# A change to a kernel

A Trainium2 kernel in raw Bass for eight cores. Each change is traced through the code before it is run; then its result is given, and at the end why.

## The inputs

From the reference program:

~~~python
kernel_name = 'mk_seq_postln_d1_jaxref_1024_ce3937'
def setup_inputs(seed: int = 0):
    np.random.seed(seed)
    _w = jnp.asarray
    def _L0_attn_setup():
        import jax, jax.numpy as jnp
        import numpy as np
        HEADS = 16
        NUM_CHUNKS = 8
        key = jax.random.key(seed)
        ks = jax.random.split(key, 6)
        B, T, C = (4, 4096, 1024)
        s = 1.0 / np.sqrt(C)
        x = jax.random.normal(ks[0], (B, T, C), jnp.float32)
        Wqkv = jax.random.normal(ks[1], (3 * C, C), jnp.float32) * s
        Wout = jax.random.normal(ks[2], (C, C), jnp.float32) * s
        bout = jnp.zeros((C,), jnp.float32)
        Wl1 = jax.random.normal(ks[3], (64, 1), jnp.float32)
        bl1 = jnp.zeros((64,), jnp.float32)
        Wl2 = jax.random.normal(ks[4], (HEADS, 64), jnp.float32) * 0.125
        bl2 = jnp.zeros((HEADS,), jnp.float32)
        return dict(x=x, Wqkv=Wqkv, Wout=Wout, bout=bout, Wl1=Wl1, bl1=bl1, Wl2=Wl2, bl2=bl2)
    _L0_attn_in = _L0_attn_setup()
    def _L0_ffn_setup():
        import jax, jax.numpy as jnp
        import numpy as np
        E = 8
        key = jax.random.key(seed)
        k0, k1, k2, k3 = jax.random.split(key, 4)
        B, S, H, F = (4, 4096, 1024, 4096)
        x = jax.random.normal(k0, (B, S, H), jnp.float32)
        Wr = jax.random.normal(k1, (E, H), jnp.float32) * 0.02
        W1 = jax.random.normal(k2, (E, H, F), jnp.float32) * 0.02
        b1 = jnp.zeros((E, F), jnp.float32)
        W2 = jax.random.normal(k3, (E, F, H), jnp.float32) * 0.02
        b2 = jnp.zeros((E, H), jnp.float32)
        return {'x': x, 'Wr': Wr, 'W1': W1, 'b1': b1, 'W2': W2, 'b2': b2}
    _L0_ffn_in = _L0_ffn_setup()
    _d = {
        "L0_attn_x": _L0_attn_in["x"],
        "L0_attn_Wqkv": _L0_attn_in["Wqkv"],
        "L0_attn_Wout": _L0_attn_in["Wout"],
        "L0_attn_bout": _L0_attn_in["bout"],
        "L0_attn_Wl1": _L0_attn_in["Wl1"],
        "L0_attn_bl1": _L0_attn_in["bl1"],
        "L0_attn_Wl2": _L0_attn_in["Wl2"],
        "L0_attn_bl2": _L0_attn_in["bl2"],
        "L0_ffn_Wr": _L0_ffn_in["Wr"],
        "L0_ffn_W1": _L0_ffn_in["W1"],
        "L0_ffn_b1": _L0_ffn_in["b1"],
        "L0_ffn_W2": _L0_ffn_in["W2"],
        "L0_ffn_b2": _L0_ffn_in["b2"],
    }
    _x0 = _d["L0_attn_x"]
    _d["L0_attn_x"] = jax.random.normal(jax.random.fold_in(jax.random.key(seed), 1), (8, 2048, 1024), dtype=_x0.dtype)
    del _x0
    return _d
~~~

## The kernel

This version passes the check below. Parts that the changes do not touch are left out, as marked.

~~~python
import numpy as np
import ml_dtypes
import concourse.bass as bass
import concourse.mybir as mybir
from concourse.bass_utils import run_bass_kernel_spmd
F32 = mybir.dt.float32
BF16 = mybir.dt.bfloat16
I32 = mybir.dt.int32
AF = mybir.ActivationFunctionType
ALU = mybir.AluOpType
AX = mybir.AxisListType
T = 2048
C = 1024
H = 16
FF = 4096
NE = 8
EPS = 1e-5
MAGIC = 0x5F1FFFF9
K1 = 0.703952253
K2 = 2.38924456
NP = 32
NU = 64
NT = 16
HS = 68
SEM_NAMES = (
    "cst", "lc", "c_id", "bout_in", "b2_in", "pos", "iota", "logpos", "h1", "small",
    "lam_mm", "lam", "lam0", "lsplit", "c_sel", "warm", "x0c", "l0_mm", "l0_out", "v1_mm", "v1_out", "ln_set",
    "tr_mm", "tr_out", "b6_mm", "b6_out", "b7_mm", "b7_out", "sc_mm", "av_mm", "av_out",
    "mx", "ex", "rc", "psc", "xb", "bn", "mv", "lnv", "rs", "nw", "nrm", "nrmb",
    "h_mm", "gelu", "y_mm", "z2", "rt_mm", "rt_sb", "rtt_mm", "rsm", "rex", "p7", "nmr",
    "x1t0", "x1t1", "x1id", "xb2", "bn2", "mv2", "lnv2", "rs2", "nrm2",
) + tuple(f"wq{j}" for j in range(8)) + tuple(f"wk{j}" for j in range(8)) \
  + tuple(f"wv{n}" for n in range(4)) + tuple(f"wo{n}" for n in range(4)) \
  + tuple(f"xt{b}{n}" for b in range(2) for n in range(4)) \
  + tuple(f"xs{n}" for n in range(2)) \
  + tuple(f"xr_in{i}" for i in range(6)) + tuple(f"z_st{i}" for i in range(6)) \
  + tuple(f"w1img{i}" for i in range(4)) + tuple(f"w2img{i}" for i in range(8)) \
  + tuple(f"w1_in{i}" for i in range(4)) + tuple(f"w2_in{i}" for i in range(8)) \
  + tuple(f"x1_in{i}" for i in range(2)) + tuple(f"out{i}" for i in range(4))
WO_HS = [21 + 2 * w for w in range(16)] + [53, 57, 59, 61, 63, 64, 65, 66]
WO_BY_HS = {i: w for w, i in enumerate(WO_HS)}
LN1_HS = [WO_HS[2 * t + 1] + 1 for t in range(12)]
LN1_BY_HS = {i: t for t, i in enumerate(LN1_HS)}
Z1_STEP = {(i + 1) // 2: t for t, i in enumerate(LN1_HS[:11])}
X1_DMA = 9
X1_STEP = {(i + 1) // 2 + 1: t for t, i in enumerate(LN1_HS[:X1_DMA])}
X1_BY_HS = {66: 9, 67: 10}
SLOT = [(t + 2) % 6 for t in range(NT)]
TURN = [SLOT[:t].count(SLOT[t]) for t in range(NT)]
def x_chunk_at(i):
    s, r = divmod(i - 2, 16)
    return (s + 1, r // 2) if 1 <= s <= 2 and r in (0, 2, 4, 6) else None
TR_USERS = []
B6_USERS = []
B7_USERS = []
for i in range(HS):
    g, odd = divmod(i, 2)
    if i >= 4:
        TR_USERS.append(("t", i - 4))
    if not odd:
        if g < NP:
            B6_USERS.append(("q", g))
            B7_USERS += [("l", g), ("k", g)] if g else [("k", g)]
    else:
        if g == 0:
            B6_USERS.append(("v", 0))
        if 0 < g < NP - 1:
            B6_USERS.append(("v", g + 1))
    if i in WO_BY_HS:
        B7_USERS.append(("wo", WO_BY_HS[i]))
    if i in X1_BY_HS:
        TR_USERS.append(("x1", X1_BY_HS[i]))
B7_USERS += [("wo", w) for w in range(24, 32)]
TR_USERS += [("x1", t) for t in range(11, 16)]
TR_AT = {b: n + 1 for n, b in enumerate(TR_USERS)}
B6_AT = {b: n + 1 for n, b in enumerate(B6_USERS)}
B7_AT = {b: n + 1 for n, b in enumerate(B7_USERS)}
def build_nc():
    nc = bass.Bass("TRN2", target_bir_lowering=False, dynamic_dma_scratch_size=16384)
    x_d = nc.dram_tensor("x", [T, C], F32, kind="ExternalInput")
    xt_d = nc.dram_tensor("xt", [4, 128, 4096], F32, kind="ExternalInput")
    wqk_d = nc.dram_tensor("wqk", [16, 128, 1024], F32, kind="ExternalInput")
    wv_d = nc.dram_tensor("wv", [4, 128, 2048], F32, kind="ExternalInput")
    wo_d = nc.dram_tensor("wo", [4, 128, 2048], F32, kind="ExternalInput")
    bout_d = nc.dram_tensor("bout", [C], F32, kind="ExternalInput")
    cst_d = nc.dram_tensor("cst", [128, 160], F32, kind="ExternalInput")
    lc_d = nc.dram_tensor("lc", [128, 88], F32, kind="ExternalInput")
    w1_d = nc.dram_tensor("w1", [C, FF], F32, kind="ExternalInput")
    w2_d = nc.dram_tensor("w2", [FF, C], F32, kind="ExternalInput")
    b2_d = nc.dram_tensor("b2", [C], F32, kind="ExternalInput")
    out_d = nc.dram_tensor("out", [T, C], F32, kind="ExternalOutput")
    w1img_d = nc.dram_tensor("w1img", [128, 32768], BF16, kind="Internal")
    w2img_d = nc.dram_tensor("w2img", [128, 32768], BF16, kind="Internal")
    z1_d = nc.dram_tensor("z1d", [T, C], F32, kind="Internal")
# ... lines 95 to 100 left out
    A = nc.alloc_sbuf_tensor
# ... lines 102 to 141 left out
    x1bf = at("x1bf", [128, 2048], BF16, offset=a_w2 + 28672)
    woT = at("woT", [128, 8192], BF16, offset=a_w2 + 32768)
    aoT = at("aoT", [128, 8192], BF16, offset=a_w2 + 49152)
    xring = at("xring", [128, 4096], F32, offset=a_w1f)
# ... lines 146 to 152 left out
    sc_ps = nc.alloc_psum_tensor("sc_ps", [128, 2048], F32)
    tr_ps = nc.alloc_psum_tensor("tr_ps", [128, 1024], BF16)
    av_ps = nc.alloc_psum_tensor("av_ps", [128, 512], F32)
    b6_ps = nc.alloc_psum_tensor("b6_ps", [128, 512], F32)
    b7_ps = nc.alloc_psum_tensor("b7_ps", [128, 512], F32)
    y_ps = (tr_ps[:, :].bitcast(F32), av_ps[:, :], b6_ps[:, :], b7_ps[:, :])
    sem = {s: nc.alloc_semaphore(name=s) for s in SEM_NAMES}
    def ap(t, row, np_, p0, c0, *dims):
        return bass.AP(t, p0 * row + c0, [[row, np_], *[list(d) for d in dims]])
    def xa(t, jh=None):
        buf, o = (xring, SLOT[t] * 1024) if SLOT[t] < 4 else (xres, (SLOT[t] - 4) * 1024)
        if jh is None:
            return buf[:, o:o + 1024]
        return buf[:, o + jh * 512:o + jh * 512 + 512]
    def xf(t, jh=None):
        o = (t % 2) * 1024
        if jh is None:
            return xres[:, o:o + 1024]
        return xres[:, o + jh * 512:o + jh * 512 + 512]
    def rows(d, t):
        return bass.AP(d, t * 128 * 1024, [[1024, 128], [1, 1024]])
    W1_PLACE = (2, 0, 1)
    def w1_at(f, cc):
        fb, f8 = divmod(f, 8)
        if fb == 3:
            return w1f[:, cc * 1024 + f8 * 128:cc * 1024 + f8 * 128 + 128]
        o = W1_PLACE[fb] * 8192 + cc * 1024 + f8 * 128
        return w1r[:, o:o + 128]
    W2_PLACE = (0, 1, 2, 4, 5, 6, 7, 3)
    def w2_at(f, jh):
        o = W2_PLACE[f // 4] * 4096 + (f % 4) * 1024 + jh * 512
        return w2sb[:, o:o + 512]
    def sync_program(e):
# ... lines 186 to 190 left out
        for step in range(36):
            if step == 31:
                e.wait_ge(sem["b6_mm"], B6_AT[("v", 31)])
                w1_load(e, 0)
            if step == 5:
                e.wait_ge(sem["x0c"], 2)
            if 5 <= step < 11:
                e.wait_ge(sem["b7_out"], B7_AT[("k", step)])
                if step == 7:
                    e.dma_start(bbc[:, :], bass.AP(bout_d, 0, [[0, 128], [1, 1024]])).then_inc(sem["bout_in"], 16)
# ... lines 201 to 207 left out
            if step == 31:
                e.wait_ge(sem["b7_mm"], B7_AT[("k", 31)])
                w1_load(e, 1)
                w1_load(e, 2)
# ... lines 212 to 218 left out
        z1_store(e, 14)
        e.wait_ge(sem["b7_mm"], B7_AT[("wo", 31)])
        for n in range(3, 7):
            w2_load(e, n)
        z1_store(e, 15)
        e.wait_ge(sem["xb"], 16)
        e.dma_start(bbc[:, :], bass.AP(b2_d, 0, [[0, 128], [1, 1024]])).then_inc(sem["b2_in"], 16)
        e.wait_ge(sem["tr_mm"], TR_AT[("x1", 15)])
        w2_load(e, 7)
        for t in range(2):
# ... lines 229 to 239 left out
                e.dma_start(xf(t), rows(z1_d, t + 2)).then_inc(sem[f"x1_in{t % 2}"], 16)
        for n in range(4):
            e.wait_ge(sem[f"out{n}"], 128)
        e.nop()
    def xs_load(e, n):
        e.dma_start(xring[:, n * 1024:n * 1024 + 1024],
                    bass.AP(xt_d, n * 1024, [[4096, 128], [1, 1024]])).then_inc(sem[f"xs{n}"], 16)
    def x1_dma(e, t):
        s, tt = divmod(t, 4)
        e.wait_ge(sem["nrm"], t + 1)
        e.dma_start_transpose(ap(x1T, 16384, 128, 0, s * 4096 + tt * 128, (512, 8), (1, 128)),
                              x1bf[:, (t % 2) * 1024:(t % 2) * 1024 + 1024]).then_inc(sem[f"x1t{t % 2}"], 16)
    def w1_load(e, fb):
        e.wait_ge(sem[f"w1img{fb}"], 128)
        e.dma_start(w1r[:, W1_PLACE[fb] * 8192:W1_PLACE[fb] * 8192 + 8192],
                    bass.AP(w1img_d, fb * 8192, [[32768, 128], [1, 8192]])).then_inc(sem[f"w1_in{fb}"], 16)
    def z1_store(e, t):
        e.wait_ge(sem["b7_out"], B7_AT[("wo", 2 * t + 1)])
        e.dma_start(rows(z1_d, t), xa(t)).then_inc(sem[f"z_st{SLOT[t]}"], 16)
    def xa_load(e, t):
        if t >= 6:
            e.wait_ge(sem["nrm"], t - 5)
            e.wait_ge(sem[f"z_st{SLOT[t]}"], 16 * TURN[t])
        e.dma_start(xa(t), rows(x_d, t)).then_inc(sem[f"xr_in{SLOT[t]}"], 16)
    def w2_load(e, n):
        e.wait_ge(sem[f"w2img{n}"], 64)
        e.dma_start(w2sb[:, W2_PLACE[n] * 4096:W2_PLACE[n] * 4096 + 4096],
                    bass.AP(w2img_d, n * 4096, [[32768, 128], [1, 4096]])).then_inc(sem[f"w2_in{n}"], 16)
    def xt_load(e, s, n):
        o = (s % 2) * 4096 + n * 1024
        e.dma_start(xT[:, o:o + 1024], bass.AP(xt_d, s * 128 * 4096 + n * 1024, [[4096, 128], [1, 1024]])).then_inc(
            sem[f"xt{s % 2}{n}"], 16)
    def wq_load(e, j):
        e.dma_start(wqkvT[:, j * 1024:j * 1024 + 1024], bass.AP(wqk_d, j * 128 * 1024, [[1024, 128], [1, 1024]])).then_inc(
            sem[f"wq{j}"], 16)
    def wk_load(e, j):
        e.dma_start(wqkvT[:, (8 + j) * 1024:(8 + j) * 1024 + 1024],
                    bass.AP(wqk_d, (8 + j) * 128 * 1024, [[1024, 128], [1, 1024]])).then_inc(sem[f"wk{j}"], 16)
    def wv_load(e, n):
        e.dma_start(wqkvT[:, 16384 + n * 2048:16384 + n * 2048 + 2048],
                    bass.AP(wv_d, n * 128 * 2048, [[2048, 128], [1, 2048]])).then_inc(sem[f"wv{n}"], 16)
    def wo_load(e, n):
        e.dma_start(woT[:, n * 2048:n * 2048 + 2048],
                    bass.AP(wo_d, n * 128 * 2048, [[2048, 128], [1, 2048]])).then_inc(sem[f"wo{n}"], 16)
    def gpsimd_program(e):
        wq_load(e, 0)
# ... lines 286 to 297 left out
        wv_load(e, 2)
        wv_load(e, 3)
        for j in range(4, 8):
            wq_load(e, j)
            wk_load(e, j)
        for n in range(4):
            xt_load(e, 1, n)
        for n in range(4):
            wo_load(e, n)
        for i in range(HS):
            g, odd = divmod(i, 2)
            u = i - 2
            if x_chunk_at(i) is not None:
                s, n = x_chunk_at(i)
                if n == 0:
                    e.wait_ge(sem["b6_mm"], B6_AT[("q", 8 * (s - 2) + 7)])
                    e.wait_ge(sem["b7_mm"], B7_AT[("k", 8 * (s - 2) + 7)])
                xt_load(e, s, n)
            if i in LN1_BY_HS:
                nmr_1(e, LN1_BY_HS[i])
            if 14 <= i < 66:
                image_dma(e, i - 14)
            if 0 <= u < NU:
                e.wait_ge(sem["rc"], u + 1)
                for j in range(4):
                    q = pex[:, (u % 4) * 1024 + j * 256:(u % 4) * 1024 + j * 256 + 256]
                    k = e.tensor_scalar(q, q, rr[:, (u % 2) * 4 + j:(u % 2) * 4 + j + 1], 1.0, ALU.mult, ALU.mult)
                k.then_inc(sem["psc"], 1)
            if i >= 17 and i % 4 == 1:
                add_bout(e, (i - 17) // 4)
        for t in range(13, 16):
            add_bout(e, t)
        e.wait_ge(sem["b7_out"], B7_AT[("k", 31)])
        e.wait_ge(sem["tr_mm"], TR_AT[("t", 63)])
        e.wait_ge(sem["av_mm"], 32)
        for f in range(12):
            e.dma_start(w2sb[:, f * 1024:f * 1024 + 1024],
                        bass.AP(w2_d, f * 128 * C, [[C, 128], [1, 1024]])).then_inc(sem[f"w2_in{f // 4}"], 16)
        for t in range(12, 16):
            nmr_1(e, t)
    def nmr_1(e, t):
        if t < 12:
            e.wait_ge(sem["rs"], t + 1)
        else:
            e.wait_ge(sem["nw"], 9 * (t - 11))
        e.tensor_scalar(nmr[:, t:t + 1], mv[:, 2 * t:2 * t + 1], rstd[:, t:t + 1], -1.0, ALU.mult, ALU.mult).then_inc(sem["nmr"], 1)
    def image_dma(e, n):
        if n < 32:
            fb, cc = divmod(n, 8)
            e.dma_start(bass.AP(w1img_d, fb * 8192 + cc * 1024, [[32768, 128], [1, 1024]]),
                        bass.AP(w1_d, cc * 128 * FF + fb * 1024, [[FF, 128], [1, 1024]])).then_inc(sem[f"w1img{fb}"], 16)
        else:
            f = n - 20
            e.dma_start(bass.AP(w2img_d, f * 1024, [[32768, 128], [1, 1024]]),
                        bass.AP(w2_d, f * 128 * C, [[C, 128], [1, 1024]])).then_inc(sem[f"w2img{f // 4}"], 16)
    def add_bout(e, t):
        if t == 0:
            e.wait_ge(sem["bout_in"], 16)
        e.wait_ge(sem[f"xr_in{SLOT[t]}"], 16 * (TURN[t] + 1))
        e.tensor_tensor(xa(t), xa(t), bbc[:, :], ALU.add).then_inc(sem["xb"], 1)
    def tensor_program(e):
        def mm(out, lhsT, rhs, start, stop):
            return e.matmul(out, lhsT, rhs, start=start, stop=stop, skip_group_check=True)
        def tr_bank(unit):
            if TR_AT[unit] > 1:
                e.wait_ge(sem["tr_out"], TR_AT[unit] - 1)
        def b6_bank(unit):
            if B6_AT[unit] > 1:
                e.wait_ge(sem["b6_out"], B6_AT[unit] - 1)
        def b7_bank(unit):
            if B7_AT[unit] > 1:
                e.wait_ge(sem["b7_out"], B7_AT[unit] - 1)
        def eight(dst, src):
            for cc in range(8):
                i = e.transpose(dst[:, cc * 128:cc * 128 + 128], src(cc), identbf[:, :])
            return i
        def x1_transpose(t):
            tr_bank(("x1", t))
            if t < 12:
                e.wait_ge(sem["nrm"], t + 1)
            else:
                e.wait_ge(sem["nrmb"], t - 11)
            o = (t % 2) * 1024
            eight(tr_ps, lambda cc: x1bf[:, o + cc * 128:o + cc * 128 + 128]).then_inc(sem["tr_mm"], 1)
        def xt_ready(s, n):
            e.wait_ge(sem[f"xt{s % 2}{n}"], 16 * (s // 2 + (1 if s % 2 or n >= 2 else 0)))
        def xT_at(s, cc, c0, n):
            o = (s % 2) * 4096 + cc * 512 + c0
            return xT[:, o:o + n]
        def q_unit(g):
            s, p = divmod(g, 8)
            b6_bank(("q", g))
            if s == 0:
                e.wait_ge(sem[f"wq{p}"], 16)
            for cc in range(8):
                if s and p == 0 and cc % 2 == 0:
                    xt_ready(s, cc // 2)
                i = mm(b6_ps[:, :], wqkvT[:, p * 1024 + cc * 128:p * 1024 + cc * 128 + 128], xT_at(s, cc, 0, 512), cc == 0, cc == 7)
            i.then_inc(sem["b6_mm"], 1)
        def zeros(n):
            for _ in range(n):
                mm(av_ps[:, :], pex[:, 512:640], pex[:, 0:512], True, True)
        def first_qk():
            def q(*ccs):
                for cc in ccs:
                    i = mm(b6_ps[:, :], wqkvT[:, cc * 128:cc * 128 + 128], xT_at(0, cc, 0, 512), cc == 0, cc == 7)
                return i
            def k(*ccs):
                for cc in ccs:
                    i = mm(b7_ps[:, :], wqkvT[:, 8192 + cc * 128:8192 + cc * 128 + 128], xT_at(0, cc, 0, 512), cc == 0, cc == 7)
                return i
            e.wait_ge(sem["warm"], 1)
# ... lines 410 to 425 left out
            xt_ready(0, 3)
            q(6, 7).then_inc(sem["b6_mm"], 1)
            k(6, 7).then_inc(sem["b7_mm"], 1)
            e.wait_ge(sem["c_sel"], 16)
            e.wait_ge(sem["lsplit"], 5)
            mm(av_ps[:, :], sel[:, 0:128], lamq[:, 0:512], True, True).then_inc(sem["l0_mm"], 1)
        def k_unit(g):
            s, p = divmod(g, 8)
            b7_bank(("k", g))
            if s == 0:
                e.wait_ge(sem[f"wk{p}"], 16)
            for cc in range(8):
                o = (8 + p) * 1024 + cc * 128
                i = mm(b7_ps[:, :], wqkvT[:, o:o + 128], xT_at(s, cc, 0, 512), cc == 0, cc == 7)
            i.then_inc(sem["b7_mm"], 1)
        def v_unit(m):
            s, r = divmod(m, 8)
            hv, tt = divmod(r, 4)
            if m != 1:
                b6_bank(("v", m))
            if m < 4:
                bank = y_ps[0] if m == 1 else b6_ps
                a, half = divmod(m, 2)
                e.wait_ge(sem[f"wv{a}"], 16)
                for t2 in range(2):
                    for cc in range(8):
                        o = 16384 + a * 2048 + cc * 256
                        i = mm(bank[:, t2 * 256:t2 * 256 + 256], xT_at(0, cc, (2 * half + t2) * 128, 128),
                               wqkvT[:, o:o + 256], cc == 0, cc == 7)
            else:
                for cc in range(8):
                    if s and r == 0 and cc % 2 == 0:
                        xt_ready(s, cc // 2)
                    if m == 4 and cc % 4 == 0:
                        e.wait_ge(sem[f"wv{2 + cc // 4}"], 16)
                    wv = ap(wqkvT, 24576, 128, 0, 16384 + cc * 256, (2048, 2), (1, 256)) if hv == 0 else \
                        wqkvT[:, 20480 + cc * 512:20480 + cc * 512 + 512]
                    i = mm(b6_ps[:, :], xT_at(s, cc, tt * 128, 128), wv, cc == 0, cc == 7)
            i.then_inc(sem["v1_mm" if m == 1 else "b6_mm"], 1)
        def wo_unit(w):
            s, r = divmod(w, 8)
            tt, jh = divmod(r, 2)
            b7_bank(("wo", w))
            if r == 0:
                e.wait_ge(sem["av_out"], 8 * s + 8)
            for cc in range(8):
                if w < 2 and cc % 4 == 0:
                    e.wait_ge(sem[f"wo{2 * jh + cc // 4}"], 16)
                o = (s % 2) * 4096 + cc * 512 + tt * 128
                i = mm(b7_ps[:, :], aoT[:, o:o + 128], woT[:, jh * 4096 + cc * 512:jh * 4096 + cc * 512 + 512], cc == 0, cc == 7)
            i.then_inc(sem["b7_mm"], 1)
        def score_pair(g):
            e.wait_ge(sem["b6_out"], B6_AT[("q", g)])
            e.wait_ge(sem["b7_out"], B7_AT[("k", g)])
            if g:
                e.wait_ge(sem["ex"], 2 * g)
            else:
                e.wait_ge(sem["lam"], 4)
            for c in range(2):
                o = (g % 4) * 512 + c * 256
                for qb in range(2):
                    for hh in range(2):
                        i = mm(sc_ps[:, c * 1024 + hh * 512 + qb * 256:c * 1024 + hh * 512 + qb * 256 + 256],
                               ap(qT, 2048, 64, 64 * hh, o + qb * 128, (1, 128)),
                               ap(kT, 2048, 64, 64 * hh, o, (1, 256)), True, True)
                i.then_inc(sem["sc_mm"], 1)
        def p_transpose(u):
            tr_bank(("t", u))
            e.wait_ge(sem["psc"], u + 1)
            if u == 0:
                e.wait_ge(sem["v1_out"], 1)
                e.wait_ge(sem["c_id"], 16)
            for hh in range(2):
                for kb in range(2):
                    for qb in range(2):
                        o = (u % 4) * 1024 + (hh * 2 + qb) * 256 + kb * 128
                        d = (hh * 2 + kb) * 256 + qb * 128
                        i = e.transpose(tr_ps[:, d:d + 128], pex[:, o:o + 128], identbf[:, :])
            i.then_inc(sem["tr_mm"], 1)
        def av_pair(g):
            n = g // 4
            e.wait_ge(sem["tr_out"], TR_AT[("t", 2 * g + 1)])
            if g:
                e.wait_ge(sem["av_out"], g)
            e.wait_ge(sem["b6_out"], B6_AT[("v", 4 * n + 3 if n else 3 * (g // 2))])
            for c in range(2):
                for kb in range(2):
                    for hh in range(2):
                        o = (n % 2) * 2048 + (2 * c + kb) * 512 + (g % 4) * 128 + hh * 64
                        i = mm(ap(av_ps, 512, 64, 64 * hh, c * 256, (1, 256)), vtok[:, o:o + 64],
                               pts[:, c * 1024 + (hh * 2 + kb) * 256:c * 1024 + (hh * 2 + kb) * 256 + 256],
                               kb == 0, kb == 1)
            i.then_inc(sem["av_mm"], 1)
        def h_unit(gi, f):
            n = 32 * gi + f
            if n < 4:
                e.wait_ge(sem["ex"], 63 + n // 2)
            else:
                e.wait_ge(sem["gelu"], n - 3)
            if gi == 0 and f % 8 == 0:
                e.wait_ge(sem[f"w1_in{f // 8}"], 16)
            if f == 0:
                if gi == 0:
                    e.wait_ge(sem["x1t0"], 16 * ((X1_DMA + 1) // 2))
                    e.wait_ge(sem["x1t1"], 16 * (X1_DMA // 2))
                if gi >= 2:
                    e.wait_ge(sem["tr_out"], TR_AT[("x1", 4 * gi + 3)])
            for cc in range(8):
                o = gi * 4096 + cc * 512
                i = mm(sc_ps[:, (n % 4) * 512:(n % 4) * 512 + 512], w1_at(f, cc), x1T[:, o:o + 512], cc == 0, cc == 7)
            i.then_inc(sem["h_mm"], 1)
        def y_unit(gi, tt, jh):
# ... lines 538 to 542 left out
            for f in range(32):
                if n < 2 and f % 4 == 0:
                    e.wait_ge(sem[f"w2_in{f // 4}"], 64 if f < 12 else 16)
                if tt == 0 and jh == 0:
                    e.wait_ge(sem["gelu"], 32 * gi + f + 1)
                i = mm(y_ps[n % 4], hT[:, f * 512 + tt * 128:f * 512 + tt * 128 + 128], w2_at(f, jh), f == 0, f == 31)
                if n == 0 and f == 15:
                    router_back()
            i.then_inc(sem["y_mm"], 1)
        def router_scores():
            e.wait_ge(sem["tr_out"], TR_AT[("x1", 15)])
            e.wait_ge(sem["b7_out"], B7_AT[("wo", 31)])
            e.wait_ge(sem["small"], 1)
            for cc in range(8):
                for s in range(4):
                    i = mm(ap(b7_ps, 512, 8, 32 * s, 0, (1, 512)), wrT[:, cc * 8:cc * 8 + 8],
                           x1T[:, s * 4096 + cc * 512:s * 4096 + cc * 512 + 512], cc == 0, cc == 7)
            i.then_inc(sem["rt_mm"], 1)
        def router_back():
            e.wait_ge(sem["rt_sb"], 1)
            e.wait_ge(sem["cst"], 16)
            for tt in range(4):
                i = e.transpose(b6_ps[:, tt * 128:tt * 128 + 128], lsc[:, tt * 128:tt * 128 + 128], identf)
            i.then_inc(sem["rtt_mm"], 1)
        def lam_unit(s):
            e.wait_ge(sem["h1"], s + 1)
            i = mm(ap(sc_ps, 2048, 16, 0, s * 512, (1, 512)), lc[0:64, 0:16], h1[:, s * 512:s * 512 + 512], True, True)
            i.then_inc(sem["lam_mm"], 1)
        def lam_rows(g):
            s, p = divmod(g, 8)
            b7_bank(("l", g))
            if p == 0:
                e.wait_ge(sem["lsplit"], 5 * s + 5)
            mm(b7_ps[:, :], sel[:, p * 128:p * 128 + 128], lamq[:, s * 512:s * 512 + 512], True, True).then_inc(sem["b7_mm"], 1)
        first_qk()
        for i in range(HS):
            g, odd = divmod(i, 2)
            u = i - 2
            if i == 64:
                p_transpose(u - 2)
            if 0 <= u < NU and not odd:
                score_pair(u // 2)
            first = odd and i not in WO_BY_HS and i - 1 not in X1_BY_HS
            if first and 0 <= u - 2 < NU:
                p_transpose(u - 2)
            if not odd and 0 < g < NP:
                lam_rows(g)
            if not odd and 0 < g < NP:
                q_unit(g)
            if odd:
                if g == 0:
                    v_unit(0)
                if g + 1 < NP:
                    v_unit(g + 1)
            if i == 66:
                wo_unit(WO_BY_HS[i])
            if not first and 0 <= u - 2 < NU and i != 64:
                p_transpose(u - 2)
            if not odd and 0 < g < NP:
                k_unit(g)
            if i in WO_BY_HS and i != 66:
                wo_unit(WO_BY_HS[i])
            if i == 67:
                h_unit(0, 1)
            if 0 <= u - 2 < NU and (u - 2) % 2:
                av_pair((u - 2) // 2)
            if i in X1_BY_HS:
                x1_transpose(X1_BY_HS[i])
            if i == 66:
                h_unit(0, 0)
            if i == 67:
                h_unit(0, 2)
                h_unit(0, 3)
        for f in range(4, 32):
            h_unit(0, f)
            if f < 20 and f % 2:
                wo_unit(24 + (f - 4) // 2)
            if f in (6, 12, 16, 20, 23):
                x1_transpose({6: 11, 12: 12, 16: 13, 20: 14, 23: 15}[f])
            if f == 29:
                router_scores()
        for gi in range(4):
            if gi:
                for f in range(32):
                    h_unit(gi, f)
            for tt in range(4):
                for jh in range(2):
                    y_unit(gi, tt, jh)
    def scalar_program(e):
        xs_load(e, 1)
        e.wait_ge(sem["pos"], 1)
        e.activation(lnt[:, 2:3], posb[:, 4:5], AF.Ln).then_inc(sem["ln_set"], 1)
# ... lines 635 to 655 left out
        for i in range(HS):
            g, odd = divmod(i, 2)
            u = i - 2
            if i in LN1_BY_HS and i != 65:
                rstd_rows(e, LN1_BY_HS[i])
            if not odd and 0 < g < NP:
                lam_out(e, g)
            if 0 <= u < NU:
                e.wait_ge(sem["mx"], u + 1)
                if u >= 4:
                    e.wait_ge(sem["tr_mm"], TR_AT[("t", u - 4)])
# ... lines 667 to 669 left out
                exp_part(e, u, 1)
            if odd and 0 <= u < NU:
                exp_part(e, u, 2)
                exp_part(e, u, 3).then_inc(sem["ex"], 1)
            if not odd and 0 < g < NP:
                q_out(e, g)
            if odd:
                if g == 0:
                    v_out(e, 0)
                if g + 1 < NP:
                    v_out(e, g + 1)
            if not odd and 0 <= u < NU:
                exp_part(e, u, 2)
                exp_part(e, u, 3).then_inc(sem["ex"], 1)
            if 0 <= u - 2 < NU and (u - 2) % 2:
                av_out(e, (u - 2) // 2)
            if i == 65:
# ... lines 687 to 706 left out
    def rstd_rows(e, t):
        e.wait_ge(sem["mv"], t + 1)
        e.activation(lnt[:, 2:3], mv[:, 2 * t + 1:2 * t + 2], AF.Ln, bias=posb[:, 4:5], scale=1.0).then_inc(sem["lnv"], 1)
        e.wait_ge(sem["lnv"], t + 1)
        e.activation(rstd[:, t:t + 1], lnt[:, 2:3], AF.Exp, scale=-0.5).then_inc(sem["rs"], 1)
    def ln1_act(e, t):
        e.wait_ge(sem["nmr"], t + 1)
        if 2 <= t < X1_DMA + 2:
            e.wait_ge(sem[f"x1t{t % 2}"], 16 * (t // 2))
        elif t >= 2:
            e.wait_ge(sem["tr_mm"], TR_AT[("x1", t - 2)])
        e.activation(x1bf[:, (t % 2) * 1024:(t % 2) * 1024 + 1024], xa(t), AF.Identity, bias=nmr[:, t:t + 1],
                     scale=rstd[:, t:t + 1]).then_inc(sem["nrm"], 1)
    def rstd_out(e, t):
        e.wait_ge(sem["mv2"], t + 1)
        e.activation(lnt[:, 2:3], mv2[:, (t % 2) * 2 + 1:(t % 2) * 2 + 2], AF.Ln, bias=posb[:, 4:5], scale=1.0).then_inc(sem["lnv2"], 1)
        e.wait_ge(sem["lnv2"], t - 11)
        e.activation(rs2[:, t % 2:t % 2 + 1], lnt[:, 2:3], AF.Exp, scale=-0.5).then_inc(sem["rs2"], 1)
    def gelu(e, n):
        gi, f = divmod(n, 32)
        e.wait_ge(sem["h_mm"], n + 1)
        if gi and f == 0:
            e.wait_ge(sem["y_mm"], 8 * gi)
        if n == 0:
            e.wait_ge(sem["sc_mm"], 64)
            e.wait_ge(sem["cst"], 16)
        if n == 24:
            e.wait_ge(sem["av_mm"], 32)
        e.activation(hT[:, f * 512:f * 512 + 512], sc_ps[:, (n % 4) * 512:(n % 4) * 512 + 512], AF.Gelu,
                     bias=cst[:, f:f + 1], scale=1.0).then_inc(sem["gelu"], 1)
    def exp_part(e, u, j):
        b = (u % 2) * 4 + j
        return e.activation(pex[:, (u % 4) * 1024 + j * 256:(u % 4) * 1024 + j * 256 + 256],
                            sc_ps[:, (u % 2) * 1024 + j * 256:(u % 2) * 1024 + j * 256 + 256], AF.Exp,
                            bias=nm[:, b:b + 1], scale=1.0, accum_out=sm[:, b:b + 1])
    def lam_out(e, g):
        e.wait_ge(sem["b7_mm"], B7_AT[("l", g)])
        if g >= 2:
            e.wait_ge(sem["b7_out"], B7_AT[("k", g - 2)])
        e.copy(lams[:, (g % 2) * 512:(g % 2) * 512 + 512], b7_ps[:, :]).then_inc(sem["b7_out"], 1)
    def q_out(e, g):
        e.wait_ge(sem["b6_mm"], B6_AT[("q", g)])
        if g >= 4:
            e.wait_ge(sem["sc_mm"], 2 * (g - 4) + 2)
        e.mul(qT[:, (g % 4) * 512:(g % 4) * 512 + 512], b6_ps[:, :], 0.125).then_inc(sem["b6_out"], 1)
    def v_out(e, m):
        n, tt = divmod(m, 4)
        if m == 1:
            e.wait_ge(sem["v1_mm"], 1)
        else:
            e.wait_ge(sem["b6_mm"], B6_AT[("v", m)])
        if n >= 2 and tt == 0:
            e.wait_ge(sem["av_mm"], 4 * (n - 2) + 4)
        if m < 4:
            a, half = divmod(m, 2)
            e.copy(ap(vtok, 4096, 128, 0, half * 1024 + a * 256, (512, 2), (1, 256)),
                   (y_ps[0] if m == 1 else b6_ps[:, :]).rearrange("p (a b) -> p a b", a=2)).then_inc(
                sem["v1_out" if m == 1 else "b6_out"], 1)
        else:
            o = (n % 2) * 2048 + tt * 512
            e.copy(vtok[:, o:o + 512], b6_ps[:, :]).then_inc(sem["b6_out"], 1)
    def av_out(e, g):
        s, p = divmod(g, 8)
        e.wait_ge(sem["av_mm"], g + 1)
        if s >= 2 and p == 0:
            e.wait_ge(sem["b7_mm"], B7_AT[("wo", 8 * (s - 2) + 7)])
        o = (s % 2) * 4096 + p * 512
        e.copy(aoT[:, o:o + 512], av_ps[:, :]).then_inc(sem["av_out"], 1)
    def x1_rows(e, t):
        e.wait_ge(sem[f"x1_in{t % 2}"], 16 * (t // 2 + 1))
        e.activation(xf(t), xf(t), AF.Identity, bias=nmr[:, t:t + 1], scale=rstd[:, t:t + 1]).then_inc(sem["x1id"], 1)
    def vector_program(e):
# ... lines 779 to 781 left out
        e.memset(posb[:, 4:5], EPS).then_inc(sem["pos"], 1)
        e.memset(lamq[:, :], 0.0).then_inc(sem["lam0"], 1)
        for n in range(2):
            e.wait_ge(sem[f"xs{n}"], 16)
            e.tensor_copy(xT[:, n * 1024:n * 1024 + 1024], xring[:, n * 1024:n * 1024 + 1024]).then_inc(sem["x0c"], 1)
        e.wait_ge(sem["lam0"], 1)
        lam_split(e, 0)
        e.wait_ge(sem["lc"], 16)
        e.tensor_copy(wrT[:, :], lc[:, 24:88]).then_inc(sem["small"], 1)
        e.memset(lsc[:, :], 0.0).then_inc(sem["lam0"], 1)
        for i in range(HS):
            g, odd = divmod(i, 2)
            u = i - 2
            if i == 64:
                pt_out(e, u - 2)
            if 0 <= u < NU and not odd:
                row_max(e, u)
                row_max(e, u + 1)
            if 0 <= u - 2 < NU and i != 64:
                pt_out(e, u - 2)
            if not odd:
                if g < NP:
                    k_out(e, g)
            elif g < 3:
                lam_split(e, g + 1)
            if i in WO_BY_HS:
                z1_half(e, WO_BY_HS[i])
            if 0 <= u < NU:
                e.wait_ge(sem["ex"], u + 1)
                if u >= 2:
                    e.wait_ge(sem["psc"], u - 1)
                e.reciprocal(rr[:, (u % 2) * 4:(u % 2) * 4 + 4], sm[:, (u % 2) * 4:(u % 2) * 4 + 4]).then_inc(sem["rc"], 1)
            if i in WO_BY_HS:
                z1_stats(e, WO_BY_HS[i])
            if i in X1_BY_HS:
                x1_out(e, X1_BY_HS[i])
        for w in range(24, 32):
            z1_half(e, w)
            z1_stats(e, w)
            if w == 24:
                x1_out(e, 11)
            if w % 2:
                ln1_rows(e, w // 2)
            if w % 2 and w > 25:
                x1_out(e, w // 2 - 1)
        x1_out(e, 15)
        router_out(e)
        for t in range(NT):
            ln2_tile(e, t)
    def pt_out(e, v):
        e.wait_ge(sem["tr_mm"], TR_AT[("t", v)])
        if v >= 2:
            e.wait_ge(sem["av_mm"], v // 2)
        e.tensor_copy(pts[:, (v % 2) * 1024:(v % 2) * 1024 + 1024], tr_ps[:, :]).then_inc(sem["tr_out"], 1)
    def row_max(e, u):
        e.wait_ge(sem["sc_mm"], u + 1)
        e.tensor_reduce(nm[:, (u % 2) * 4:(u % 2) * 4 + 4],
                        ap(sc_ps, 2048, 128, 0, (u % 2) * 1024, (256, 4), (1, 256)),
                        AX.X, ALU.max, negate=True).then_inc(sem["mx"], 1)
    def eight_of(t):
        return t[:, :].rearrange("p (a b) -> p a b", a=8)
    def lam_split(e, s):
        o = s * 512
        row, mid = lamrow[:, o:o + 512], lmid[:, o:o + 512]
        hi, mid_q, lo_q = (lamq[32 * n:32 * n + 16, o:o + 512] for n in range(3))
        e.wait_ge(sem["lam"], s + 1)
        e.tensor_copy(hi, row).then_inc(sem["lsplit"], 1)
        e.wait_ge(sem["lsplit"], 5 * s + 1)
        e.tensor_tensor(row, row, hi, ALU.subtract).then_inc(sem["lsplit"], 1)
        e.wait_ge(sem["lsplit"], 5 * s + 2)
        e.tensor_copy(mid, row).then_inc(sem["lsplit"], 1)
        e.tensor_copy(mid_q, row).then_inc(sem["lsplit"], 1)
        e.wait_ge(sem["lsplit"], 5 * s + 3)
        e.tensor_tensor(lo_q, row, mid, ALU.subtract).then_inc(sem["lsplit"], 1)
    def k_out(e, g):
        e.wait_ge(sem["b7_mm"], B7_AT[("k", g)])
        if g:
            e.wait_ge(sem["b7_out"], B7_AT[("l", g)])
        else:
            e.wait_ge(sem["l0_out"], 1)
        if g >= 4:
            e.wait_ge(sem["sc_mm"], 2 * (g - 4) + 2)
        e.tensor_tensor(kT[:, (g % 4) * 512:(g % 4) * 512 + 512], b7_ps[:, :], lams[:, (g % 2) * 512:(g % 2) * 512 + 512],
                        ALU.mult).then_inc(sem["b7_out"], 1)
    def z1_half(e, w):
        t, jh = divmod(w, 2)
        e.wait_ge(sem["b7_mm"], B7_AT[("wo", w)])
        e.wait_ge(sem["xb"], t + 1)
        e.tensor_tensor(xa(t, jh), b7_ps[:, :], xa(t, jh), ALU.add).then_inc(sem["b7_out"], 1)
    def z1_stats(e, w):
        t, jh = divmod(w, 2)
        e.wait_ge(sem["b7_out"], B7_AT[("wo", w)])
        if t:
            e.wait_ge(sem["mv"], t)
        e.bn_stats(bns[:, jh * 6:jh * 6 + 6], xa(t, jh)).then_inc(sem["bn"], 1)
        if jh:
            e.wait_ge(sem["bn"], w + 1)
            e.bn_aggr(mv[:, 2 * t:2 * t + 2], bns[:, 0:12]).then_inc(sem["mv"], 1)
    def rsqrt(e, n0, var, y):
        v, t = lnt[:, 0:1], lnt[:, 1:2]
        e.tensor_scalar(v, var, EPS, None, ALU.add).then_inc(sem["nw"], 1)
        e.wait_ge(sem["nw"], n0 + 1)
        e.tensor_scalar(t.bitcast(I32), v.bitcast(I32), 1, None, ALU.logical_shift_right).then_inc(sem["nw"], 1)
        e.wait_ge(sem["nw"], n0 + 2)
        e.tensor_scalar(y.bitcast(I32), t.bitcast(I32), -1.0, float(MAGIC), ALU.mult, ALU.add).then_inc(sem["nw"], 1)
        for r, (a, b) in enumerate(((-K1, K1 * K2), (-0.5, 1.5))):
            e.wait_ge(sem["nw"], n0 + 3 * r + 3)
            e.scalar_tensor_tensor(t, v, y, y, ALU.mult, ALU.mult).then_inc(sem["nw"], 1)
            e.wait_ge(sem["nw"], n0 + 3 * r + 4)
            e.tensor_scalar(t, t, a, b, ALU.mult, ALU.add).then_inc(sem["nw"], 1)
            e.wait_ge(sem["nw"], n0 + 3 * r + 5)
            e.tensor_tensor(y, y, t, ALU.mult).then_inc(sem["nw"], 1)
    def ln1_rows(e, t):
        e.wait_ge(sem["mv"], t + 1)
        rsqrt(e, 9 * (t - 12), mv[:, 2 * t + 1:2 * t + 2], rstd[:, t:t + 1])
        e.wait_ge(sem["nw"], 9 * (t - 12) + 9)
        e.wait_ge(sem["tr_mm"], TR_AT[("x1", t - 2)])
        e.tensor_scalar(x1bf[:, (t % 2) * 1024:(t % 2) * 1024 + 1024], xa(t), mv[:, 2 * t:2 * t + 1], rstd[:, t:t + 1],
                        ALU.subtract, ALU.mult).then_inc(sem["nrmb"], 1)
    def x1_out(e, t):
        s, tt = divmod(t, 4)
        e.wait_ge(sem["tr_mm"], TR_AT[("x1", t)])
        e.tensor_copy(ap(x1T, 16384, 128, 0, s * 4096 + tt * 128, (512, 8), (1, 128)), eight_of(tr_ps)).then_inc(sem["tr_out"], 1)
    def router_out(e):
        e.wait_ge(sem["rt_mm"], 1)
        e.tensor_copy(lsc[:, :], b7_ps[:, :]).then_inc(sem["rt_sb"], 1)
        e.wait_ge(sem["rtt_mm"], 1)
        logits = ap(b6_ps, 512, 128, 0, 0, (128, 4), (32, 4), (1, 8))
        m, s, r = rst[:, 0:16], rst[:, 16:32], rst[:, 32:48]
        ex = lsc[:, 0:128].rearrange("p (a b c) -> p a b c", a=4, b=4)
# ... lines 912 to 914 left out
        e.wait_ge(sem["rex"], 1)
        e.tensor_reduce(s, ex, AX.X, ALU.add).then_inc(sem["rsm"], 1)
        e.wait_ge(sem["rsm"], 3)
        e.reciprocal(r, s).then_inc(sem["rsm"], 1)
        e.wait_ge(sem["rsm"], 4)
        e.tensor_tensor(p7[:, :], r, ap(lsc, 512, 128, 0, 7, (8, 16)), ALU.mult).then_inc(sem["p7"], 1)
    def ln2_tile(e, t):
# ... lines 922 to 926 left out
        e.wait_ge(sem["x1id"], t + 1)
        e.scalar_tensor_tensor(xf(t), bbc[:, :], p, xf(t), ALU.mult, ALU.add).then_inc(sem["xb2"], 1)
        e.wait_ge(sem["xb2"], t + 1)
        for jh in range(2):
            e.wait_ge(sem["y_mm"], 2 * t + jh + 1)
            e.scalar_tensor_tensor(xf(t, jh), y_ps[(2 * t + jh) % 4], p, xf(t, jh), ALU.mult, ALU.add).then_inc(sem["z2"], 1)
            e.wait_ge(sem["z2"], 2 * t + jh + 1)
            if t:
# ... lines 935 to 946 left out
        for jh in range(2):
# ... lines 948 to 951 left out
        def _(eng):
            tensor_program(eng)
        @block.vector
        def _(eng):
            vector_program(eng)
        @block.scalar
        def _(eng):
            scalar_program(eng)
        @block.gpsimd
        def _(eng):
            gpsimd_program(eng)
        @block.sync
        def _(eng):
            sync_program(eng)
    return nc
_NC_CACHE = None
# ... lines 968 to 1006 left out
~~~

## The check

Each version is built for the chip and then run in the instruction-level simulator with its race detector on. The run must end, and the outputs must be finite and agree with the reference within bounds. A version can fail by a data race, a semaphore race, a deadlock, NaN or inf, wrong values, a read of memory that it has not written, or a refusal by the build. The simulator fills memory that was never written with NaN and refuses most reads of bytes that still belong to an earlier tile.

## Change 1, to the kernel above

~~~diff
--- before.py
+++ after.py
@@ -39,12 +39,12 @@
   + tuple(f"x1_in{i}" for i in range(2)) + tuple(f"out{i}" for i in range(4))
 WO_HS = [21 + 2 * w for w in range(16)] + [53, 57, 59, 61, 63, 64, 65, 66]
 WO_BY_HS = {i: w for w, i in enumerate(WO_HS)}
+WO_IN_B6 = (20, 22)
 LN1_HS = [WO_HS[2 * t + 1] + 1 for t in range(12)]
 LN1_BY_HS = {i: t for t, i in enumerate(LN1_HS)}
 Z1_STEP = {(i + 1) // 2: t for t, i in enumerate(LN1_HS[:11])}
 X1_DMA = 9
 X1_STEP = {(i + 1) // 2 + 1: t for t, i in enumerate(LN1_HS[:X1_DMA])}
-X1_BY_HS = {66: 9, 67: 10}
 SLOT = [(t + 2) % 6 for t in range(NT)]
 TURN = [SLOT[:t].count(SLOT[t]) for t in range(NT)]
 def x_chunk_at(i):
@@ -67,11 +67,9 @@
         if 0 < g < NP - 1:
             B6_USERS.append(("v", g + 1))
     if i in WO_BY_HS:
-        B7_USERS.append(("wo", WO_BY_HS[i]))
-    if i in X1_BY_HS:
-        TR_USERS.append(("x1", X1_BY_HS[i]))
+        (B6_USERS if WO_BY_HS[i] in WO_IN_B6 else B7_USERS).append(("wo", WO_BY_HS[i]))
 B7_USERS += [("wo", w) for w in range(24, 32)]
-TR_USERS += [("x1", t) for t in range(11, 16)]
+TR_USERS += [("x1", t) for t in range(9, 16)]
 TR_AT = {b: n + 1 for n, b in enumerate(TR_USERS)}
 B6_AT = {b: n + 1 for n, b in enumerate(B6_USERS)}
 B7_AT = {b: n + 1 for n, b in enumerate(B7_USERS)}
@@ -255,6 +253,8 @@
                     bass.AP(w1img_d, fb * 8192, [[32768, 128], [1, 8192]])).then_inc(sem[f"w1_in{fb}"], 16)
     def z1_store(e, t):
         e.wait_ge(sem["b7_out"], B7_AT[("wo", 2 * t + 1)])
+        if 2 * t in WO_IN_B6:
+            e.wait_ge(sem["b6_out"], B6_AT[("wo", 2 * t)])
         e.dma_start(rows(z1_d, t), xa(t)).then_inc(sem[f"z_st{SLOT[t]}"], 16)
     def xa_load(e, t):
         if t >= 6:
@@ -313,9 +313,9 @@
                     e.wait_ge(sem["b6_mm"], B6_AT[("q", 8 * (s - 2) + 7)])
                     e.wait_ge(sem["b7_mm"], B7_AT[("k", 8 * (s - 2) + 7)])
                 xt_load(e, s, n)
-            if i in LN1_BY_HS:
+            if i in LN1_BY_HS and i < 65:
                 nmr_1(e, LN1_BY_HS[i])
-            if 14 <= i < 66:
+            if 14 <= i < 65:
                 image_dma(e, i - 14)
             if 0 <= u < NU:
                 e.wait_ge(sem["rc"], u + 1)
@@ -323,6 +323,10 @@
                     q = pex[:, (u % 4) * 1024 + j * 256:(u % 4) * 1024 + j * 256 + 256]
                     k = e.tensor_scalar(q, q, rr[:, (u % 2) * 4 + j:(u % 2) * 4 + j + 1], 1.0, ALU.mult, ALU.mult)
                 k.then_inc(sem["psc"], 1)
+            if i == 65:
+                image_dma(e, i - 14)
+            if i in LN1_BY_HS and i >= 65:
+                nmr_1(e, LN1_BY_HS[i])
             if i >= 17 and i % 4 == 1:
                 add_bout(e, (i - 17) // 4)
         for t in range(13, 16):
@@ -465,15 +469,19 @@
         def wo_unit(w):
             s, r = divmod(w, 8)
             tt, jh = divmod(r, 2)
-            b7_bank(("wo", w))
+            if w in WO_IN_B6:
+                b6_bank(("wo", w))
+            else:
+                b7_bank(("wo", w))
             if r == 0:
                 e.wait_ge(sem["av_out"], 8 * s + 8)
             for cc in range(8):
                 if w < 2 and cc % 4 == 0:
                     e.wait_ge(sem[f"wo{2 * jh + cc // 4}"], 16)
                 o = (s % 2) * 4096 + cc * 512 + tt * 128
-                i = mm(b7_ps[:, :], aoT[:, o:o + 128], woT[:, jh * 4096 + cc * 512:jh * 4096 + cc * 512 + 512], cc == 0, cc == 7)
-            i.then_inc(sem["b7_mm"], 1)
+                i = mm((b6_ps if w in WO_IN_B6 else b7_ps)[:, :], aoT[:, o:o + 128],
+                       woT[:, jh * 4096 + cc * 512:jh * 4096 + cc * 512 + 512], cc == 0, cc == 7)
+            i.then_inc(sem["b6_mm" if w in WO_IN_B6 else "b7_mm"], 1)
         def score_pair(g):
             e.wait_ge(sem["b6_out"], B6_AT[("q", g)])
             e.wait_ge(sem["b7_out"], B7_AT[("k", g)])
@@ -582,7 +590,7 @@
                 p_transpose(u - 2)
             if 0 <= u < NU and not odd:
                 score_pair(u // 2)
-            first = odd and i not in WO_BY_HS and i - 1 not in X1_BY_HS
+            first = odd and i < 64 and i not in WO_BY_HS
             if first and 0 <= u - 2 < NU:
                 p_transpose(u - 2)
             if not odd and 0 < g < NP:
@@ -594,25 +602,30 @@
                     v_unit(0)
                 if g + 1 < NP:
                     v_unit(g + 1)
-            if i == 66:
-                wo_unit(WO_BY_HS[i])
-            if not first and 0 <= u - 2 < NU and i != 64:
+            if not first and 0 <= u - 2 < NU and i < 64:
                 p_transpose(u - 2)
             if not odd and 0 < g < NP:
                 k_unit(g)
-            if i in WO_BY_HS and i != 66:
+            if i in WO_BY_HS and i < 65:
                 wo_unit(WO_BY_HS[i])
-            if i == 67:
-                h_unit(0, 1)
-            if 0 <= u - 2 < NU and (u - 2) % 2:
+            if 0 <= u - 2 < NU and (u - 2) % 2 and i < 65:
                 av_pair((u - 2) // 2)
-            if i in X1_BY_HS:
-                x1_transpose(X1_BY_HS[i])
+            if i == 65:
+                p_transpose(61)
+                wo_unit(22)
+                av_pair(30)
             if i == 66:
+                wo_unit(23)
+                p_transpose(62)
                 h_unit(0, 0)
             if i == 67:
+                p_transpose(63)
+                h_unit(0, 1)
+                av_pair(31)
                 h_unit(0, 2)
+                x1_transpose(9)
                 h_unit(0, 3)
+                x1_transpose(10)
         for f in range(4, 32):
             h_unit(0, f)
             if f < 20 and f % 2:
@@ -797,24 +810,28 @@
             if 0 <= u < NU and not odd:
                 row_max(e, u)
                 row_max(e, u + 1)
-            if 0 <= u - 2 < NU and i != 64:
+            if i == 64:
+                pt_out(e, u - 1)
+            if 0 <= u - 2 < NU and i not in (64, 65):
                 pt_out(e, u - 2)
             if not odd:
                 if g < NP:
                     k_out(e, g)
             elif g < 3:
                 lam_split(e, g + 1)
-            if i in WO_BY_HS:
+            if i in WO_BY_HS and i != 65:
                 z1_half(e, WO_BY_HS[i])
             if 0 <= u < NU:
                 e.wait_ge(sem["ex"], u + 1)
                 if u >= 2:
                     e.wait_ge(sem["psc"], u - 1)
                 e.reciprocal(rr[:, (u % 2) * 4:(u % 2) * 4 + 4], sm[:, (u % 2) * 4:(u % 2) * 4 + 4]).then_inc(sem["rc"], 1)
+            if i == 65:
+                z1_half(e, WO_BY_HS[i])
             if i in WO_BY_HS:
                 z1_stats(e, WO_BY_HS[i])
-            if i in X1_BY_HS:
-                x1_out(e, X1_BY_HS[i])
+        x1_out(e, 9)
+        x1_out(e, 10)
         for w in range(24, 32):
             z1_half(e, w)
             z1_stats(e, w)
@@ -865,12 +882,19 @@
                         ALU.mult).then_inc(sem["b7_out"], 1)
     def z1_half(e, w):
         t, jh = divmod(w, 2)
-        e.wait_ge(sem["b7_mm"], B7_AT[("wo", w)])
         e.wait_ge(sem["xb"], t + 1)
-        e.tensor_tensor(xa(t, jh), b7_ps[:, :], xa(t, jh), ALU.add).then_inc(sem["b7_out"], 1)
+        if w in WO_IN_B6:
+            e.wait_ge(sem["b6_mm"], B6_AT[("wo", w)])
+            e.tensor_tensor(xa(t, jh), b6_ps[:, :], xa(t, jh), ALU.add).then_inc(sem["b6_out"], 1)
+        else:
+            e.wait_ge(sem["b7_mm"], B7_AT[("wo", w)])
+            e.tensor_tensor(xa(t, jh), b7_ps[:, :], xa(t, jh), ALU.add).then_inc(sem["b7_out"], 1)
     def z1_stats(e, w):
         t, jh = divmod(w, 2)
-        e.wait_ge(sem["b7_out"], B7_AT[("wo", w)])
+        if w in WO_IN_B6:
+            e.wait_ge(sem["b6_out"], B6_AT[("wo", w)])
+        else:
+            e.wait_ge(sem["b7_out"], B7_AT[("wo", w)])
         if t:
             e.wait_ge(sem["mv"], t)
         e.bn_stats(bns[:, jh * 6:jh * 6 + 6], xa(t, jh)).then_inc(sem["bn"], 1)
~~~

### Trace

1. The hunks, in order.
 - Tables: adds `WO_IN_B6 = (20, 22)`, drops `X1_BY_HS`. `("wo",20)` and `("wo",22)` move from `B7_USERS` to `B6_USERS`, and x1 tiles 9 and 10 go behind all "t" entries of `TR_USERS`.
 - `z1_store`: a second wait, on `b6_out`.
 - gpsimd: at i=65 `image_dma(51)` and `nmr_1(10)` move behind the scaling of u=63; `nmr_1(11)` stays at i=67.
 - `wo_unit`: bank b6 or b7, `b6_mm` or `b7_mm`.
 - tensor: explicit order for i=65, 66, 67.
 - vector: `pt_out(61)` moves to i=64, `z1_half(22)` goes behind the reciprocal at i=65, and `x1_out(9)`/`x1_out(10)` go behind the loop.
 - `z1_half`, `z1_stats`: choose b6 or b7.

2. Tables by hand. `WO_HS` puts w20 at i=63, w21 at 64, w22 at 65, w23 at 66. `B6_USERS` holds 32 q and 31 v entries: v31 (i=61) is 62, q31 (i=62) is 63, then wo20 is 64 and wo22 is 65. B7 runs l31, k31, wo21, wo23, wo24 to wo31. TR runs t0..t63 as 1..64, x1 9 as 65, x1 10 as 66, x1 11 as 67.

3. Does the tensor queue follow those tables?
 - i=62: `q_unit(31)`. i=63: `first` is false, so p_transpose(59), wo20, av_pair(29).
 - i=64: p_transpose(60), score_pair(31), wo21.
 - i=65: p_transpose(61), wo22, av_pair(30). The generic `av_pair` is cut by `i < 65`.
 - i=66: wo23, p_transpose(62), h0.
 - i=67: p_transpose(63), h1, av_pair(31), h2, x1 9, h3, x1 10. Next comes x1 11 at f=6.

 The order matches in all three banks, and no unit is issued twice or dropped.

4. Vector drains of tr_ps: i=64 gives `pt_out(60)`, row_max(62), row_max(63), `pt_out(61)`. i=65 is excluded, i=66 gives 62, i=67 gives 63, then x1 9 and x1 10. That is 60, 61, 62, 63 and so 64 increments before x1, in agreement with `TR_AT`.

5. Can `pt_out(61)`, placed early, block vector for ever? It needs `tr_mm` 62 and `av_mm` 30. av_pair(29) is at i=63. p_transpose(61) needs `tr_out` 61, which is `pt_out(60)`, and `psc` 62, which is gpsimd at i=63 on `rc` 62 from vector at i=63. Ahead of it on tensor, score_pair(31) needs `ex` 62, and wo21 needs k31 drained. `ex` 62 needs `mx` 62, from the row_max pair of i=62. Nothing needs the reciprocal(62) that follows `pt_out(61)`, so there is no cycle.

6. At i=65 vector does reciprocal(63), needing `ex` 64 and `psc` 62. `ex` 64 comes from scores already issued at i=64 and from `mx` 64. Then `z1_half(22)` waits for `xb` 12 (`add_bout(11)`, gpsimd i=61) and `b6_mm` 65. wo22 waits for `b6_out` 64, which vector gave at i=63 in `z1_half(20)`. av_pair(30) needs `tr_out` 62, already given by `pt_out(61)`, and `av_out` 30.

 At i=66 wo23 waits for wo21's drain (vector i=64). `pt_out(62)` needs `av_mm` 31 and p_transpose(62), whose `psc` 63 follows reciprocal(62). p_transpose(63) needs `tr_out` 63 and `psc` 64; av_pair(31) needs `tr_out` 64 from `pt_out(63)`, and `av_out` 31 from scalar's i=65. All of these are reachable.

7. Does the moved `nmr_1(10)` starve anyone? It needs `rs` 11, whose `mv` 11 comes from `z1_stats(21)` at vector i=64. Scalar's i=65 branch is left out, but the head skips `rstd_rows` at 65 and the branch stands behind the exps and `av_out(30)`. `psc` 64, now ahead of `nmr_1(10)`, needs only `rc` 64. `add_bout(12)` follows and is first needed by w24. The nmr order 10 then 11 is kept.

8. x1 9 needs `nrm` 10 and `tr_out` 64. x1 10 needs `nrm` 11 and `x1_out(9)`, which vector reaches after `pt_out(63)`. `ln1_act(11)` waits `tr_mm` 65 before overwriting x1bf half 1; its statistics come from `z1_stats(23)` at vector i=66, before the moved drains. Could gelu sit in front on scalar? h0 to h2 now precede x1 9 and need only `ex`. The old order had x1 10 before h2, so scalar's `ln1_act(10)` cannot have stood behind gelu(2). No new cycle follows from the printed lines.

9. Is bank b6 safe? wo20 writes after `b6_out` 63 (q31 read by ScalarE). VectorE's read raises it to 64, wo22 writes, VectorE raises it to 65. The Trainium skill says two engines on the same PSUM bank and quadrant at once collide; these handoffs separate writer and readers. wo20 and wo22 each start with `cc == 0`, so the clearing first matmul meets no open group. Next on b6, `router_back` waits `rt_sb`, which follows `z1_half(22)` on vector. `z1_half` has one PSUM input and one SBUF input, a legal pair.

10. Semaphores: `b6_out` now has two incrementing engines. Vector's 64th increment follows `b6_mm` 64, whose matmul waited for 63, and scalar has no later b6 drain. So 63, 64 and 65 have one meaning each. score_pair(31)'s wait for 63 is met by q31 on every schedule.

11. Readers of xa tiles 10 and 11: `z1_stats(20)` waits `b6_out` 64 and `z1_stats(22)` waits 65 before `bn_stats`. `z1_store(10)` waits wo21 on `b7_out` and wo20 on `b6_out`; `z1_store(11)` has the matching pair. `ln1_act` is behind `mv`, thus behind both halves.

12. Which orderings were lost? h0 no longer follows x1 9, nor h2 x1 10. sc_ps banks 0 and 1 are guarded by `ex` 63, banks 2 and 3 by `ex` 64. p_transpose(62) still precedes h0 and p_transpose(63) still precedes h1, so an overlap of hT with pex gains no exposure; the layout lines are left out. The aoT/woT reloads wait for `b7_mm` of wo31, and the Trainium skill states that matmuls complete in program order, so wo20 and wo22 are covered. x1T for gi=2 waits for `tr_out` 67.

13. Residue: left-out lines could still name `X1_BY_HS` or `B7_AT[("wo", 20)]`; that cannot be read here. Weighing it all, no fault appears. The riskiest new access is wo22's write into b6 after VectorE's read of wo20, closed by `b6_bank(("wo", w))` waiting `b6_out` 64. The riskiest wait is the early `pt_out(61)`, closed in step 5. The forecast is a pass.

Verdict before the run: it passes the check (chance of passing: 85 in 100).

### Result

The version passed the check. It also gave the right result on a Trainium2 chip.

## Why change 1 passed

A near version failed with a data race:

~~~text
PsumBankConflict: PSUM bank conflict (core 0): DVE READ(tr_ps) and the earlier PE WRITE(tr_ps) both use PSUM bank 4, partitions 0-31, and nothing orders them: the earlier instruction is PE instruction #2084 and engine DVE is only synchronized with PE instructions through #2076.
Prior Instruction I-2687 :  PE Matmult out=[dt.bfloat16@tr_ps_set+896:[[1024, 128], [1, 128]]] in=[dt.bfloat16@identbf_set:[[128, 128], [1, 128]], dt.bfloat16@pex_48_set+3968:[[4096, 128], [1, 128]]] start_tensor_calc=True stop_tensor_calc=True is_transpose=True tile_size=(128, 128) tile_position=(0, 0)  update:S[tr_mm]++1
[cut]
~~~

From that version to this one:

~~~diff
--- before.py
+++ after.py
@@ -591,5 +591,5 @@
             if 0 <= u < NU and not odd:
                 score_pair(u // 2)
-            first = odd and i not in WO_BY_HS
+            first = odd and i < 64 and i not in WO_BY_HS
             if first and 0 <= u - 2 < NU:
                 p_transpose(u - 2)
~~~

The change writes out the tensor order for i=65 to 67 by hand, so the generic `p_transpose` calls must stay silent there. At i=67, u−2 is 63, 67 is odd and is not in `WO_BY_HS`. Only `i < 64` in `first = odd and i < 64 and i not in WO_BY_HS` keeps the first generic call from firing ahead of the explicit `p_transpose(63)`; the second, under `not first`, is kept silent by its own `i < 64`. The passing kernel had `i - 1 not in X1_BY_HS`, with 66 in that table; the change deletes it.

The near version lacks `i < 64`, so unit 63 is transposed twice in a row. Both copies wait only for `tr_out` 63 and `psc` 64. The first copy lifts `tr_mm` to 64 and releases `pt_out(63)`, while the second writes tr_ps. The message fits: PE #2084 against #2076 is 8 apart, the 8 transposes of one unit; `tr_ps_set+896` and `pex_48_set+3968` are a unit's last transpose with u % 4 = 3. The message does not name the reading instruction; `pt_out(63)` is likely.

The rule, from a skill page and the message, is that two engines must not touch one PSUM bank and quadrant unordered. With `i < 64`, tr_ps has one writer per count. The b6 handoff holds because wo22 waits for `b6_out` 64.

The trace in hindsight. The forecast was right. One clause of step 8 is false: h0 to h2 do not all "need only `ex`", since `h_unit(0, 0)` also waits for `w1_in0`, `x1t0` and `x1t1`; the pass shows that these waits closed no cycle. Step 3 decided the case: it lists one `p_transpose(63)` at i=67 and says no unit is issued twice. It did not quote `i < 64` at i=67, which in `first` and in the `not first` branch makes this so. Step 9's closure of b6 recounts correctly: q31 is 63, wo20 is 64, wo22 is 65. The pass settles the doubts of steps 7, 8 and 13 about left-out lines in the simulator: no cycle, and no missing table name stopped the build. Steps 7 and 8 on scalar order, and step 12 on hT over pex, rested partly on lines not printed. The chip's right result is a separate run.

To carry over. When explicit calls replace part of a generic loop, evaluate each generic condition at every special index, especially where the change deletes a table that a condition used. A unit issued twice advances the counter past its table, and a reader can be released by the first copy's increment while the second copy is still writing its bank.
